# A change to a kernel

A Trainium2 kernel in Tile for eight cores. Each change is traced through the code before it is run; then its result is given, and at the end why.

## The inputs

From the reference program:

~~~python
kernel_name = 'mk_seq_preln_d1_jaxref_r4_521079'
_drawn_inputs = setup_float32
def setup_float32(seed: int=0):
    np.random.seed(seed)
    _w = jnp.asarray
    def _L0_attn_setup():
        import jax, jax.numpy as jnp
        import numpy as np
        import math
        HIDDEN = 256
        HEADS = 16
        HEAD_DIM = HIDDEN // HEADS
        MAX_POS = 512
        BATCH = 2
        SEQ = 512
        key = jax.random.key(0)
        ks = jax.random.split(key, 8)
        s = 0.02
        return {'hidden_states': jax.random.normal(ks[0], (BATCH, SEQ, HIDDEN), jnp.float32), 'Wq': jax.random.normal(ks[1], (HIDDEN, HIDDEN), jnp.float32) * s, 'bq': jnp.zeros((HIDDEN,), jnp.float32), 'Wk': jax.random.normal(ks[2], (HIDDEN, HIDDEN), jnp.float32) * s, 'bk': jnp.zeros((HIDDEN,), jnp.float32), 'Wv': jax.random.normal(ks[3], (HIDDEN, HIDDEN), jnp.float32) * s, 'bv': jnp.zeros((HIDDEN,), jnp.float32), 'dist_emb': jax.random.normal(ks[4], (2 * MAX_POS - 1, HEAD_DIM), jnp.float32) * s}
    _L0_attn_in = _L0_attn_setup()
    def _L0_ffn_setup():
        import jax, jax.numpy as jnp
        import numpy as np
        TOP_K = 2
        key = jax.random.key(0)
        ks = jax.random.split(key, 7)
        B, L, D, H, E, S = (2, 512, 256, 128, 16, 512)
        s = lambda fan_in: (1.0 / np.sqrt(fan_in)).astype(np.float32)
        return {'x': jax.random.normal(ks[0], (B, L, D), jnp.float32), 'gate_w': jax.random.normal(ks[1], (E, D), jnp.float32) * s(D), 'w1': jax.random.normal(ks[2], (E, H, D), jnp.float32) * s(D), 'w2': jax.random.normal(ks[3], (E, D, H), jnp.float32) * s(H), 'sfc1': jax.random.normal(ks[4], (S, D), jnp.float32) * s(D), 'sfc2': jax.random.normal(ks[5], (S, D), jnp.float32) * s(D), 'sfc3': jax.random.normal(ks[6], (D, S), jnp.float32) * s(S)}
    _L0_ffn_in = _L0_ffn_setup()
    _d = {'L0_attn_hidden_states': _L0_attn_in['hidden_states'], 'L0_attn_Wq': _L0_attn_in['Wq'], 'L0_attn_bq': _L0_attn_in['bq'], 'L0_attn_Wk': _L0_attn_in['Wk'], 'L0_attn_bk': _L0_attn_in['bk'], 'L0_attn_Wv': _L0_attn_in['Wv'], 'L0_attn_bv': _L0_attn_in['bv'], 'L0_attn_dist_emb': _L0_attn_in['dist_emb'], 'L0_ffn_gate_w': _L0_ffn_in['gate_w'], 'L0_ffn_w1': _L0_ffn_in['w1'], 'L0_ffn_w2': _L0_ffn_in['w2'], 'L0_ffn_sfc1': _L0_ffn_in['sfc1'], 'L0_ffn_sfc2': _L0_ffn_in['sfc2'], 'L0_ffn_sfc3': _L0_ffn_in['sfc3']}
    _x0 = _d['L0_attn_hidden_states']
    _d['L0_attn_hidden_states'] = jax.random.normal(jax.random.fold_in(jax.random.key(0), 1), (8, 1024, 256), dtype=_x0.dtype)
    del _x0
    return _d
def setup_float32(seed=0):
    import zlib
    import numpy as np
    out = dict(_drawn_inputs(seed))
    spreads = {'L0_attn_bq': (0.0, 0.8), 'L0_attn_bk': (0.0, 0.8), 'L0_attn_bv': (0.0, 0.1)}
    factors = {'L0_attn_Wq': 3.877, 'L0_attn_Wk': 3.768, 'L0_attn_dist_emb': 8.0}
    for name, (base, spread) in spreads.items():
        noise = np.random.default_rng([zlib.crc32(name.encode()), seed]).standard_normal(out[name].shape)
        drawn = base * np.exp(spread * noise) if base else spread * noise
        out[name] = jnp.asarray(drawn.astype(out[name].dtype))
    for name, factor in factors.items():
        out[name] = (out[name] * factor).astype(out[name].dtype)
    return out
def setup_inputs():
    return {k: jnp.asarray(v).astype(jnp.bfloat16) for k, v in setup_float32(0).items()}
~~~

## The kernel

This version passes the check below. Parts that the changes do not touch are left out, as marked.

~~~python
import concourse.bass as bass
from concourse import mybir
BF = mybir.dt.bfloat16
F32 = mybir.dt.float32
F16 = mybir.dt.float16
A = mybir.AluOpType
AF = mybir.ActivationFunctionType
EPS = 1e-5
def input_shard_spec():
    return {"L0_attn_hidden_states": (("core_a", "core_b", "hbm"), None, None)}
def affine_band(nc, t, n, width, pattern_step):
    nc.gpsimd.memset(t, 1.0)
    nc.gpsimd.affine_select(out=t, in_=t, compare_op=A.is_ge, fill=0.0, base=0,
                            pattern=[[-width, n]], channel_multiplier=1)
    nc.gpsimd.affine_select(out=t, in_=t, compare_op=A.is_ge, fill=0.0, base=width - 1,
                            pattern=[[width, n]], channel_multiplier=-1)
def layernorm(nc, pool, dst, src, n):
    st = pool.tile([128, n, 6], F32, name="ln_st")
    mv = pool.tile([128, n, 2], F32, name="ln_mv")
    rs = pool.tile([128, n], F32, name="ln_rs")
    for i in range(n):
        nc.vector.bn_stats(st[:, i, :], src[:, i, :])
        nc.vector.bn_aggr(mv[:, i, :], st[:, i, :])
    ve = pool.tile([128, 2, n], F32, name="ln_ve")
    nc.gpsimd.memset(ve[:, 1, :], -0.5)
    nc.vector.tensor_scalar(ve[:, 0, :], mv[:, :, 1], EPS, None, op0=A.add)
    nc.gpsimd.tensor_tensor(rs[:], ve[:, 0, :], ve[:, 1, :], op=A.pow)
    for i in range(n):
        nc.vector.tensor_scalar(dst[:, i, :], src[:, i, :], mv[:, i, 0:1], rs[:, i:i + 1],
                                op0=A.subtract, op1=A.mult)
KE_MAX = 60.0
SUM_MIN = 1e-3
SUM_MAX = 1e26
def guarded_attention(tc, ident, mask, T1, T2, KM1, QTr, QT, KT, V, x_d, x2):
    nc = tc.nc
    def mm(o, l, r, start=True, stop=True):
        nc.tensor.matmul(o, l, r, start=start, stop=stop, skip_group_check=True)
    with tc.sbuf_pool(name="ga", bufs=1) as wp, tc.psum_pool(name="gps", bufs=1) as ps:
        with tc.For_i(0, 8) as i:
            qr = wp.tile([128, 16, 16], BF, name="qr")
            nc.vector.tensor_copy(qr[:], QTr[:, bass.ds(i * 16, 16), :])
            qt = wp.tile([128, 2, 128], BF, name="qt")
            nc.vector.tensor_copy(qt[:], QT[:, :, bass.ds(i * 128, 128)])
            t2 = wp.tile([128, 1144], BF, name="t2")
            nc.vector.tensor_copy(t2[:], T2[:, bass.ds(i * 128, 1144)])
            t1 = wp.tile([128, 1144], BF, name="t1")
            nc.vector.tensor_copy(t1[:], T1[:, bass.ds(896 - i * 128, 1144)])
            a = wp.tile([128, 16, 8, 16], BF, name="ga_q1")
            b = wp.tile([128, 2, 8, 128], BF, name="ga_q2")
# ... lines 50 to 52 left out
            sc = wp.tile([128, 8, 16, 128], F32, name="sc")
            for kb in range(8):
                for g in range(4):
                    kt = ps.tile([128, 4, 128], F32, name="gkt", bufs=2)
# ... lines 57 to 60 left out
                    sg = wp.tile([128, 4, 128], F32, name="gsg", bufs=2)
# ... lines 62 to 65 left out
                for g in range(4):
                    st = ps.tile([128, 512], F32, name="gst", bufs=2)
# ... lines 68 to 78 left out
            mx = wp.tile([128, 2048], F32, name="mx")
# ... lines 80 to 83 left out
            ma = wp.tile([128, 2048], BF, name="ma")
            nc.gpsimd.partition_all_reduce(ma[:], mx[:], 128, bass.bass_isa.ReduceOp.max)
            acc = ps.tile([128, 512], F32, name="gacc")
            for kb in range(8):
                s_v = sc[:, kb, :, :].rearrange("k h q -> k (h q)")
                nc.vector.tensor_tensor(s_v, s_v, ma[:], op=A.subtract)
                pr = wp.tile([128, 16, 128], BF, name="gp")
# ... lines 91 to 94 left out
            rc = wp.tile([128, 16], F32, name="grc")
            nc.vector.reciprocal(rc[:], av[:, :, 16])
            cx = wp.tile([128, 16, 16], F32, name="gcx")
            nc.vector.tensor_tensor(cx[:], av[:, :, 0:16], rc[:].unsqueeze(2).broadcast_to([128, 16, 16]), op=A.mult)
            xb = wp.tile([128, 1, 256], BF, name="gxb")
# ... lines 100 to 102 left out
def kernel(tc, ins, outs):
    nc = tc.nc
    x_d = ins["L0_attn_hidden_states"][0]
    out_d = outs[0]
    def mm(o, l, r, start=True, stop=True):
        nc.tensor.matmul(o, l, r, start=start, stop=stop, skip_group_check=True)
    with tc.sbuf_pool(name="const", bufs=1) as cp, tc.tile_pool(name="dr", bufs=1, space=bass.MemoryType.DRAM) as dpool:
        ident = cp.tile([128, 128], BF, name="ident")
        anti = cp.tile([128, 128], BF, name="anti")
        mask = cp.tile([128, 8], F32, name="mask")
        ones = cp.tile([1, 128], BF, name="ones")
        onef = cp.tile([128, 1], F32, name="onef")
        iota = cp.tile([128, 16], F32, name="iota")
        x2 = cp.tile([128, 8, 256], F32, name="x2")
        xT = cp.tile([128, 2, 1024], BF, name="xT")
        w1T = cp.tile([128, 2, 2048], BF, name="w1T")
        w2T = cp.tile([128, 1, 4096], BF, name="w2T")
        s1T = cp.tile([128, 2, 512], BF, name="s1T")
        s2T = cp.tile([128, 2, 512], BF, name="s2T")
        s3T = cp.tile([128, 4, 256], BF, name="s3T")
        gwT = cp.tile([128, 2, 16], BF, name="gwT")
        gd = dpool.tile([16, 1024], BF, name="gd")
        class Prep:
            def __init__(self, pool, blk):
                self.pool, self.blk = pool, blk
            def t(self, shape, dt, name):
                return self.pool.tile(shape, dt, name="pr_" + name, tag="pr_" + name, bufs=2)
            def norm_a(self):
                st = self.t([128, 6], F32, "st")
                nc.vector.bn_stats(st[:], x2[:, self.blk, :])
                self.mv = self.t([128, 2], F32, "mv")
                nc.vector.bn_aggr(self.mv[:], st[:])
            def norm_b(self):
                ve = self.t([128, 2], F32, "ve")
                nc.gpsimd.memset(ve[:, 1:2], -0.5)
                nc.vector.tensor_scalar(ve[:, 0:1], self.mv[:, 1:2], EPS, None, op0=A.add)
                self.rs = self.t([128, 1], F32, "rs")
                nc.gpsimd.tensor_tensor(self.rs[:], ve[:, 0:1], ve[:, 1:2], op=A.pow)
            def norm(self):
                self.norm_a()
                self.norm_b()
            def norm2(self):
                blk, mv, rs = self.blk, self.mv, self.rs
                xn = self.t([128, 256], BF, "xn")
                nc.vector.tensor_scalar(xn[:], x2[:, blk, :], mv[:, 0:1], rs[:], op0=A.subtract, op1=A.mult)
                self.xn = xn
            def turn(self):
                blk = self.blk
                nc.sync.dma_start_transpose(out=xT[:, :, blk * 128:(blk + 1) * 128], in_=self.xn[:])
            def logits(self, dst, fresh):
                blk = self.blk
                self.lg = dst
                for c in range(2):
                    mm(dst, xT[:, c, blk * 128:(blk + 1) * 128], gwT[:, c, :], start=(fresh and c == 0), stop=(c == 1))
            def gate_steps(self):
# ... lines 158 to 166 left out
                def a():
                    nc.gpsimd.memset(ds[:, 16:32], 0.0)
                    nc.vector.tensor_copy(lg[:], self.lg)
                    nc.vector.max(m8[:], lg[:])
                def b():
                    nc.vector.max_index(ix[:], m8[:], lg[:])
                    nc.vector.tensor_copy(xf[:], ix[:, 0:2])
                    nc.vector.tensor_tensor(w[:, 2:3], m8[:, 0:1], m8[:, 1:2], op=A.subtract)
                def c():
                    nc.scalar.activation(w[:, 3:4], w[:, 2:3], AF.Tanh, scale=0.5)
                def d():
                    nc.vector.tensor_scalar(w[:, 0:1], w[:, 3:4], 0.5, 0.5, op0=A.mult, op1=A.add)
                    nc.vector.tensor_scalar(w[:, 1:2], w[:, 3:4], -0.5, 0.5, op0=A.mult, op1=A.add)
                def e():
                    for k in range(2):
                        nc.vector.tensor_scalar(g2[:, k, :], iota[:], xf[:, k:k + 1], w[:, k:k + 1], op0=A.is_equal, op1=A.mult)
                def f():
                    nc.vector.tensor_tensor(ds[:, 0:16], g2[:, 0, :], g2[:, 1, :], op=A.add)
                def g():
                    for k in range(4):
                        nc.vector.transpose(dt[:, 32 * k:32 * k + 32], ds[32 * k:32 * k + 32, :])
                    nc.gpsimd.dma_start(out=gd[:, blk * 128:(blk + 1) * 128], in_=dt[0:16, :])
                return [a, b, c, d, e, f, g]
            def gates(self):
                for step in self.gate_steps():
                    step()
        with tc.sbuf_pool(name="att", bufs=1) as ap:
            T1 = ap.tile([128, 2048], BF, name="T1")
            T2 = ap.tile([128, 2048], BF, name="T2")
            KM1 = ap.tile([128, 128, 8, 16], BF, name="KM1")
            QTr = ap.tile([128, 128, 16], BF, name="QTr")
            QT = ap.tile([128, 2, 1024], BF, name="QT")
            KT = ap.tile([128, 2, 1024], BF, name="KT")
            V = ap.tile([128, 8, 16, 17], BF, name="V")
            KTr = ap.tile([128, 128, 16], BF, name="KTr")
            B2n = ap.tile([128, 16, 16], BF, name="B2n")
            bnd = ap.tile([128, 2], F32, name="bnd")
            okk = ap.tile([1, 1], F32, name="okk")
            den = ap.tile([128, 8, 16], F32, name="den")
            flag = ap.tile([1, 1], mybir.dt.int32, name="flag")
            with tc.sbuf_pool(name="attw", bufs=1) as wp, \
                    tc.psum_pool(name="psS", bufs=2) as psS, tc.psum_pool(name="psK", bufs=2) as psK, \
                    tc.psum_pool(name="psA", bufs=1) as psA:
                def slot(shape, name, dt=BF):
                    return wp.tile(shape, dt, name=name, tag="eKE", bufs=6)
                def bank2(shape, name, dt=F32):
                    return psS.tile(shape, dt, name=name, tag="st")
                def bank1(shape, name, k, dt=F32):
                    return psA.tile(shape, dt, name=name, tag=f"acc{k % 2}")
                WT = wp.tile([128, 3, 2, 256], BF, name="WT", tag="QM1", bufs=3)
                bias = wp.tile([1, 3, 256], BF, name="bias", tag="QM2", bufs=3)
                xx = slot([128, 2, 8, 256], "xx")
                x_sb, xn = xx[:, 0], xx[:, 1]
                for g in range(2):
                    nc.sync.dma_start(out=x_sb[:, 4 * g:4 * g + 4, :], in_=x_d.rearrange("(p j) c -> p j c", j=8)[:, 4 * g:4 * g + 4, :])
                E_d = ins["L0_attn_dist_emb"]
                nc.scalar.dma_start(out=B2n[:, 0:4, :], in_=E_d[511:1023, :].rearrange("(m p) d -> p m d", p=128))
                nc.scalar.dma_start(out=B2n[:, 4:11, :], in_=E_d[0:896, :].rearrange("(m p) d -> p m d", p=128))
                nc.scalar.dma_start(out=B2n[:, 12:16, :], in_=E_d[1022:1023, :].unsqueeze(1).broadcast_to([128, 4, 16]))
                nc.scalar.dma_start(out=B2n[:, 11, :], in_=E_d[1022:1023, :].broadcast_to([128, 16]))
                nc.scalar.dma_start(out=B2n[0:127, 11, :], in_=E_d[896:1023, :])
                for i in (1, 0, 2):
                    nc.gpsimd.dma_start(out=bias[:, i, :], in_=ins["L0_attn_b" + "qkv"[i]][:].unsqueeze(0))
                for i in (1, 0, 2):
                    nc.sync.dma_start_transpose(out=WT[:, i, :, :], in_=ins["L0_attn_W" + "qkv"[i]][:, :])
                nc.gpsimd.memset(ident[:], 0.0)
                nc.gpsimd.affine_select(out=ident[:], in_=ident[:], compare_op=A.not_equal, fill=1.0,
                                        base=0, pattern=[[-1, 128]], channel_multiplier=1)
                nc.gpsimd.memset(anti[:], 0.0)
                nc.gpsimd.affine_select(out=anti[:], in_=anti[:], compare_op=A.not_equal, fill=1.0,
                                        base=-127, pattern=[[1, 128]], channel_multiplier=1)
                affine_band(nc, mask[:], 8, 16, 0)
                nc.vector.memset(ones[:], 1.0)
                nc.vector.memset(onef[:], 1.0)
                nc.gpsimd.iota(iota[:], pattern=[[1, 16]], base=0, channel_multiplier=0, allow_small_or_imprecise_dtypes=True)
                BB = slot([16, 2, 2048], "BB")
                def table(rev):
                    for m4 in range(4):
                        tb = bank1([16, 512], "tb", m4)
                        for i in range(4):
                            m = 4 * m4 + i
                            mm(tb[:, i * 128:(i + 1) * 128], B2n[:, 15 - m if rev else m, :], anti[:] if rev else ident[:])
                        nc.scalar.copy(BB[:, int(rev), m4 * 512:(m4 + 1) * 512], tb[:])
                    for j in range(8):
                        if rev:
                            nc.gpsimd.dma_start(out=T1[16 * j:16 * j + 16, 0:2040], in_=BB[:, 1, 8 - j:8 - j + 2040])
                        else:
                            nc.sync.dma_start(out=T2[16 * j:16 * j + 16, 0:2040], in_=BB[:, 0, 7 - j:7 - j + 2040])
                table(False)
                layernorm(nc, wp, xn, x_sb, 8)
                xnT = slot([128, 2, 1024], "xnT")[:]
                xnTj = xnT.rearrange("h c (p j) -> h c j p", j=8)
                for c in range(2):
                    for g in range(2):
                        tp = bank1([128, 4, 128], "tp", g, BF)
                        for j in range(4):
                            nc.tensor.transpose(tp[:, j, :], xn[:, 4 * g + j, c * 128:(c + 1) * 128], ident[:])
                        if c == 0:
                            nc.vector.tensor_copy(xnTj[:, c, 4 * g:4 * g + 4, :], tp[:])
                        else:
                            nc.scalar.copy(xnTj[:, c, 4 * g:4 * g + 4, :], tp[:])
                QKn = slot([128, 2, 16, 8, 16], "QKn")
                def natural(i):
                    for g in range(2):
                        q = bank2([128, 4, 256], "nat")
                        for j in range(4):
                            mm(q[:, j, :], ones[0:1, 0:128], bias[:, i, :], start=(j % 2 == 0), stop=False)
                            for c in range(2):
                                mm(q[:, j, :], xnTj[:, c, 4 * g + j, :], WT[:, i, c, :], start=False, stop=(c == 1))
                        dst = QKn[:, i, :, 4 * g:4 * g + 4, :]
                        src = q[:].rearrange("p j (h d) -> p h j d", d=16)
                        if g == 0:
                            nc.scalar.copy(dst, src)
                        else:
                            nc.vector.tensor_copy(dst, src)
                def byrow(i, dst):
                    for h8 in range(2):
                        tp = bank2([128, 8, 128], "tp", BF)
                        for h in range(8):
                            nc.tensor.transpose(tp[:, h, :], QKn[:, i, h8 * 8 + h, :, :].rearrange("p j d -> p (j d)"), ident[:])
                        if h8 == 0:
                            nc.scalar.copy(dst[:, :, 0:8], tp[:].rearrange("r h p -> r p h"))
                        else:
                            nc.vector.tensor_copy(dst[:, :, 8:16], tp[:].rearrange("r h p -> r p h"))
                def km_mask(k0, k1):
                    for j in range(8):
                        nc.vector.tensor_scalar(KM1[:, 16 * k0:16 * k1, j, :], KTr[:, 16 * k0:16 * k1, :], mask[:, j:j + 1], None, op0=A.mult)
                qm1, qm2 = {}, {}
                def prep_jobs(s, both=True):
                    def q1(j):
                        if j == 0:
                            qm1[s] = wp.tile([128, 16, 8, 16], BF, name="QM1", tag="QM1", bufs=3)
                        nc.vector.tensor_scalar(qm1[s][:, :, j, :], QTr[:, 16 * s:16 * s + 16, :], mask[:, j:j + 1], None, op0=A.mult)
                    def q2(j):
                        if j == 0:
                            qm2[s] = wp.tile([128, 2, 8, 128], BF, name="QM2", tag="QM2", bufs=3)
                        o, i = qm2[s][:, :, j, :], QT[:, :, 128 * s:128 * s + 128]
                        if both:
                            nc.scalar.mul(o, i, mask[:, j:j + 1])
                        else:
                            nc.vector.tensor_scalar(o, i, mask[:, j:j + 1], None, op0=A.mult)
                    if both:
                        return [lambda j=j: q1(j) for j in range(8)], [lambda j=j: q2(j) for j in range(8)]
                    return [lambda f=f, j=j: f(j) for f in (q1, q2) for j in range(8)]
                def prep_q1(s):
                    for f in prep_jobs(s, False)[:8]:
                        f()
                def prep_q2(s):
                    for f in prep_jobs(s, False)[8:]:
                        f()
                natural(1)
                byrow(1, KTr)
                km_mask(0, 1)
                natural(0)
                table(True)
                def transposed(i, dst, sc, co, hf, k):
                    q = bank1([128, 512], "qt", k)
                    mm(q[:], bias[:, i, co * 128:(co + 1) * 128], ones[0:1, 0:1].broadcast_to([1, 512]), start=True, stop=False)
                    for c in range(2):
                        mm(q[:], WT[:, i, c, co * 128:(co + 1) * 128], xnT[:, c, hf * 512:(hf + 1) * 512], start=False, stop=(c == 1))
                    if k == 0:
                        nc.scalar.mul(dst[:, co, hf * 512:(hf + 1) * 512], q[:], sc)
                    else:
                        nc.vector.tensor_scalar(dst[:, co, hf * 512:(hf + 1) * 512], q[:], sc, None, op0=A.mult)
                def values(kb2):
                    q = bank1([128, 2, 256], "v", kb2)
                    for kk in range(2):
                        kb = 2 * kb2 + kk
                        mm(q[:, kk, :], ones[0:1, 0:128], bias[:, 2, :], start=(kk == 0), stop=False)
                        for c in range(2):
                            mm(q[:, kk, :], xnT[:, c, kb * 128:(kb + 1) * 128], WT[:, 2, c, :], start=False, stop=(c == 1))
                    src = q[:].rearrange("p k (h d) -> p k h d", d=16)
                    if kb2 % 2 == 0:
                        nc.scalar.copy(V[:, 2 * kb2:2 * kb2 + 2, :, 0:16], src)
                    else:
                        nc.vector.tensor_copy(V[:, 2 * kb2:2 * kb2 + 2, :, 0:16], src)
                eKE = {}
                def summed(c, kb):
                    return kb % 2 == 1 and (c, kb) not in ((0, 1), (3, 7))
                def ke_half(c, kb, u, hh):
                    g = summed(c, kb)
                    dt = F16 if g else BF
                    if u == 0 and hh == 0:
                        eKE[c, kb] = slot([128, 16, 256], "eKE", dt)
                    dst = eKE[c, kb]
                    kt = psK.tile([128, 2, 256], F32, name="kt")
                    for i in range(2):
                        p = 16 * kb + 4 * u + 2 * hh + i
                        x0 = 256 * c + 1016 - 8 * p
                        mm(kt[:, i, :], KM1[:, p, :, :].rearrange("r j h -> r (j h)"), T2[:, x0:x0 + 256])
                    sg = wp.tile([128, 2, 256], dt, name="sg", tag="sg", bufs=10)
                    if g and hh == 1 and u % 2 == 1:
                        nc.scalar.copy(sg[:], kt[:])
                    elif g:
                        nc.vector.tensor_copy(sg[:], kt[:])
                    else:
                        nc.scalar.activation(sg[:], kt[:], AF.Exp)
                    for i in range(2):
                        pl = 4 * u + 2 * hh + i
                        eng = nc.sync if i % 2 == 0 else nc.gpsimd
                        eng.dma_start(out=dst[8 * pl:8 * pl + 8, :, :].rearrange("k h q -> k (h q)"), in_=sg[:, i, :])
                def ke_pair(n, hh):
                    c, m, u = units[n]
                    ke_half(c, 2 * m, u, hh)
                    ke_half(c, 2 * m + 1, u, hh)
                acc = {}
                pt = {}
                def s_unit(c, kb, u):
                    sub, ul = u // 2, u % 2
                    st = psS.tile([128, 2, 512], F32, name="st")
                    for b in range(2):
                        bank = st[:, b, :].rearrange("k (h p j) -> k h p j", h=16, j=8)
                        for pp_ in range(4):
                            pl = 8 * u + 4 * b + pp_
                            p = 32 * c + pl
                            x0 = 1016 - 8 * p + 128 * kb
                            mm(bank[:, :, pp_, :], T1[:, x0:x0 + 128],
                               qm1[2 * c + sub][:, pl - 16 * sub, :, :].rearrange("r j h -> r h j"), start=(pp_ == 0), stop=False)
                        for cc in range(2):
                            ql = 64 * u + 32 * b
                            mm(st[:, b, cc * 256:(cc + 1) * 256], KT[:, cc, kb * 128:(kb + 1) * 128],
                               qm2[2 * c + sub][:, cc, :, ql - 128 * sub:ql - 128 * sub + 32], start=False, stop=(cc == 1))
                    s_v = st[:].rearrange("k b (h q) -> k b h q", h=16)
                    def views():
                        if ul == 0:
                            pt[c, kb, sub] = wp.tile([128, 16, 128], BF, name="p", tag="p", bufs=4)
                        return (pt[c, kb, sub][:, :, 64 * ul:64 * ul + 64].rearrange("k h (b q) -> k b h q", b=2),
                                eKE[c, kb][:, :, 64 * u:64 * u + 64].rearrange("k h (b q) -> k b h q", b=2))
                    if summed(c, kb):
                        def first():
                            e_v = eKE[c, kb][:, :, 64 * u:64 * u + 64].rearrange("k h (b q) -> k b h q", b=2)
                            nc.vector.tensor_tensor(s_v, s_v, e_v, op=A.add)
                        def second():
                            p_v, e_v = views()
                            nc.scalar.activation(p_v, s_v, AF.Exp)
                    else:
                        eS = wp.tile([128, 2, 16, 32], BF, name="eS", tag="eS", bufs=2)
                        def first():
                            nc.scalar.activation(eS[:].rearrange("k b h q -> k (b h q)"), st[:].rearrange("k b n -> k (b n)"), AF.Exp)
                        def second():
                            p_v, e_v = views()
                            nc.vector.tensor_tensor(p_v, eS[:], e_v, op=A.mult)
                    return first, second
                def pv(n, c, kb, sub):
                    if kb == 0:
                        acc[c, sub] = psA.tile([128, 512], F32, name=f"acc{sub}", tag=f"acc{sub}")
                    for h in range(16):
                        mm(acc[c, sub][:, h * 17:(h + 1) * 17], pt[c, kb, sub][:, h, :], V[:, kb, h, :],
                           start=(kb == 0 and h == 0), stop=(kb == 7))
                    if kb == 7:
                        finish(n + 1, c, sub)
                later = []
                def finish(n, c, sub):
                    blk = 2 * c + sub
                    av = acc[c, sub][:, 0:272].rearrange("q (h e) -> q h e", e=17)
                    rc = wp.tile([128, 16], F32, name="rc", tag="rc", bufs=2)
                    cx = wp.tile([128, 16, 16], F32, name="cx", tag="cx", bufs=2)
                    pr = Prep(wp, blk)
                    def a():
                        nc.vector.tensor_copy(den[:, blk, :], av[:, :, 16])
                        if blk == 7:
                            check_sums()
                        nc.vector.reciprocal(rc[:], av[:, :, 16])
                    def b():
                        nc.vector.tensor_tensor(cx[:], av[:, :, 0:16], rc[:].unsqueeze(2).broadcast_to([128, 16, 16]), op=A.mult)
                    def d():
                        nc.vector.tensor_tensor(x2[:, blk, :], cx[:].rearrange("q h d -> q (h d)"), xb[blk][:], op=A.add)
                    t = 2 * n
                    steps = [(t, a), (t + 1, b), (t + 2, d)]
                    if c < 3:
                        steps += [(t + 3, pr.norm_a), (t + 4, pr.norm_b), (t + 6, pr.norm2), (t + 8, pr.turn),
                                  (t + 15, lambda: pr.logits(acc[c + 1, sub][:, 272:288], False))]
                        for k, at in enumerate((16, 17, 19, 20, 21, 22, 23)):
                            steps.append((t + at, lambda k=k: pr.gs[k]()))
                        steps.append((t + 15.5, lambda: setattr(pr, "gs", pr.gate_steps())))
                    later.extend(steps)
                def check_sums():
                    lo = wp.tile([128, 8, 16], F32, name="lo")
                    nc.vector.tensor_scalar(lo[:], den[:], SUM_MIN, None, op0=A.is_ge)
                    nc.vector.scalar_tensor_tensor(lo[:], den[:], SUM_MAX, lo[:], op0=A.is_le, op1=A.mult)
                    ok = wp.tile([128, 1], F32, name="ok")
                    nc.vector.tensor_reduce(ok[:], lo[:], axis=mybir.AxisListType.XY, op=A.min)
                    cnt = psS.tile([1, 1], F32, name="cnt", tag="st")
                    mm(cnt[:], ok[:], onef[:])
                    nc.vector.tensor_scalar(flag[:], cnt[:], okk[:], 127.5, op0=A.mult, op1=A.is_lt)
                def ke_bound(t0):
                    ab = wp.tile([128, 16, 16], F32, name="ab")
                    sse = wp.tile([128, 16], F32, name="sse")
                    sk = wp.tile([128, 3, 4], F32, name="sk")
                    mx = wp.tile([1, 2], F32, name="bmx")
                    X = mybir.AxisListType.X
                    steps = [lambda: nc.vector.scalar_tensor_tensor(ab[:], B2n[:], -1.0, B2n[:], op0=A.mult, op1=A.max),
                             lambda: nc.vector.tensor_reduce(sse[:], ab[:], axis=X, op=A.add),
                             lambda: nc.vector.tensor_reduce(bnd[:, 1:2], sse[:], axis=X, op=A.max)]
                    for g in range(4):
                        kg = KTr[:, 32 * g:32 * g + 32, :].rearrange("r p h -> r (p h)")
                        steps.append(lambda g=g, kg=kg: nc.vector.tensor_reduce(sk[:, 0, g:g + 1], kg, axis=X, op=A.max))
                        steps.append(lambda g=g, kg=kg: nc.vector.tensor_reduce(sk[:, 1, g:g + 1], kg, axis=X, op=A.min))
                    steps += [lambda: nc.vector.tensor_scalar(sk[:, 2, :], sk[:, 1, :], -1.0, None, op0=A.mult),
                              lambda: nc.vector.tensor_tensor(sk[:, 0, :], sk[:, 0, :], sk[:, 2, :], op=A.max),
                              lambda: nc.vector.tensor_reduce(bnd[:, 0:1], sk[:, 0, :], axis=X, op=A.max)]
                    for k in range(2):
                        pad = wp.tile([128, 32], F32, name="bpad", bufs=2)
                        row = wp.tile([32, 128], F32, name="brow")
                        nc.gpsimd.memset(pad[:], 0.0)
                        steps.append(lambda k=k, pad=pad: nc.vector.tensor_copy(pad[:, 0:1], bnd[:, k:k + 1]))
                        def turn(pad=pad, row=row):
                            for g in range(4):
                                nc.vector.transpose(row[:, 32 * g:32 * g + 32], pad[32 * g:32 * g + 32, :])
                        steps.append(turn)
                        steps.append(lambda k=k, row=row: nc.vector.tensor_reduce(mx[:, k:k + 1], row[0:1, :], axis=X, op=A.max))
                    steps += [lambda: nc.vector.tensor_tensor(okk[:], mx[:, 0:1], mx[:, 1:2], op=A.mult),
                              lambda: nc.vector.tensor_scalar(okk[:], okk[:], KE_MAX, None, op0=A.is_le)]
                    for k, f in enumerate(steps):
                        later.append((t0 + k, f))
                units = [(c, m, u) for c in range(4) for m in range(4) for u in range(4)]
                LEAD = 6
                xb = {}
                with tc.manual_schedule(engines={mybir.EngineType.PE, mybir.EngineType.Activation, mybir.EngineType.SP, mybir.EngineType.DVE}):
                    nc.gpsimd.memset(V[:], 1.0)
                    ke_half(0, 0, 0, 0)
                    ke_half(0, 0, 0, 1)
                    byrow(0, QTr)
                    km_mask(1, 2)
                    ke_half(0, 0, 1, 0)
                    ke_half(0, 0, 1, 1)
                    prep_q1(0)
                    transposed(0, QT, 1.0, 0, 0, 0)
                    transposed(0, QT, 1.0, 1, 0, 1)
                    ke_half(0, 0, 2, 0)
                    ke_half(0, 0, 2, 1)
                    ke_half(0, 0, 3, 0)
                    ke_half(0, 0, 3, 1)
                    transposed(1, KT, 0.25, 0, 0, 0)
                    transposed(1, KT, 0.25, 1, 0, 1)
                    prep_q2(0)
                    for u in range(4):
                        ke_half(0, 1, u, 0)
                        ke_half(0, 1, u, 1)
                    km_mask(2, 4)
                    values(0)
                    values(1)
                    for n in (4, 5):
                        ke_pair(n, 0)
                        ke_pair(n, 1)
                    prep_q1(1)
                    prep_q2(1)
                    extra = [lambda: (values(2), values(3), km_mask(4, 6)),
                             lambda: (transposed(1, KT, 0.25, 0, 1, 0), transposed(1, KT, 0.25, 1, 1, 1),
                                      transposed(0, QT, 1.0, 0, 1, 0), transposed(0, QT, 1.0, 1, 1, 1)),
                             lambda: km_mask(6, 8)]
                    pend = []
                    wl = [(gwT[:], ins["L0_ffn_gate_w"][:, :]), (s1T[:], ins["L0_ffn_sfc1"][:, :]),
                          (s2T[:], ins["L0_ffn_sfc2"][:, :]), (s3T[:], ins["L0_ffn_sfc3"][:, :])]
                    for e in range(0, 16, 4):
                        wl.append((w1T[:, :, e * 128:(e + 4) * 128], ins["L0_ffn_w1"][e:e + 4, :, :].rearrange("e h d -> (e h) d")))
                        wl.append((w2T[:, :, e * 256:(e + 4) * 256], ins["L0_ffn_w2"][e:e + 4, :, :].rearrange("e d h -> (e d) h")))
                    def run_later(n):
                        later.sort(key=lambda e: e[0])
                        while later and later[0][0] <= n:
                            later.pop(0)[1]()
                    before = []
                    jobs1, jobs2 = [], []
                    for n, (c, m, u) in enumerate(units):
                        it = 4 * m + u
                        more = n + LEAD < len(units)
                        if more:
                            ke_pair(n + LEAD, 0)
                        for f in before:
                            f()
                        run_later(2 * n + 1)
                        if c < 3 and it == 4:
                            jobs1, jobs2 = prep_jobs(2 * c + 2)
                        if c < 3 and it == 14:
                            jobs1, jobs2 = prep_jobs(2 * c + 3)
                        k1 = 2 * (it % 2) if 4 <= it < 14 else 4 * (it % 2)
                        k2 = 2 * (1 - it % 2) if 4 <= it < 14 else 3 - 2 * (it % 2)
                        for f in jobs1[:k1]:
                            f()
                        jobs1 = jobs1[k1:]
                        f1, f2 = s_unit(c, 2 * m, u)
                        if more:
                            ke_pair(n + LEAD, 1)
                        f1()
                        g1, g2 = s_unit(c, 2 * m + 1, u)
                        g1()
                        before = [g2, f2]
                        if u % 2 == 1:
                            pend += [(n + 1, c, 2 * m, u // 2), (n + 2, c, 2 * m + 1, u // 2)]
                        while pend and pend[0][0] <= n:
                            pv(n, *pend.pop(0)[1:])
                        if extra:
                            extra.pop(0)()
                        for f in jobs2[:k2]:
                            f()
                        jobs2 = jobs2[k2:]
                        if it == 10:
                            for sub in range(2):
                                b = 2 * c + sub
                                xb[b] = wp.tile([128, 256], BF, name="xb", tag="xb", bufs=4)
                                nc.sync.dma_start(out=xb[b][:], in_=x_d[b * 128:(b + 1) * 128, :])
                        if n == 8:
                            ke_bound(17)
                        if n >= 8 and n % 2 == 0 and wl:
                            o, w = wl.pop(0)
                            nc.sync.dma_start_transpose(out=o, in_=w)
                    for f in before:
                        f()
                    while pend:
                        run_later(2 * n + 3)
                        pv(n, *pend.pop(0)[1:])
                    run_later(10 ** 6)
            unsafe = nc.values_load(flag[0:1, 0:1], min_val=0, max_val=1)
            with tc.If(unsafe == 1):
                guarded_attention(tc, ident, mask, T1, T2, KM1, QTr, QT, KT, V, x_d, x2)
                with tc.sbuf_pool(name="gprep", bufs=1) as gp, tc.psum_pool(name="gprep_ps", bufs=2) as gps:
                    for blk in range(6):
# ... lines 584 to 587 left out
                        lg = gps.tile([128, 16], F32, name="glg")
                        pr.logits(lg[:], True)
                        pr.gates()
        with tc.sbuf_pool(name="ffn", bufs=1) as fp, tc.psum_pool(name="fps", bufs=1) as ps:
            pieces = [(0, 512), (512, 384), (896, 128)]
            Gs = [fp.tile([128, 16, n], BF, name=f"G{t0}") for t0, n in pieces]
            def load_gates(i):
                t0, n = pieces[i]
                for e4 in range(4):
                    nc.sync.dma_start(out=Gs[i][:, 4 * e4:4 * e4 + 4, :],
                                      in_=gd[4 * e4:4 * e4 + 4, t0:t0 + n].unsqueeze(0).broadcast_to([128, 4, n]))
            load_gates(0)
            every = [fp.tile([128, 8, n * 2], BF, name=f"every{t0}") for t0, n in pieces]
            with tc.collective(replica_groups=[list(range(8))], shared_outs=[e[:] for e in every], sems=3) as cc:
                for i, (t0, n) in enumerate(pieces):
                    nt = n // 128
                    ts = slice(t0, t0 + n)
                    G = Gs[i]
                    ys = [ps.tile([128, 2, 256], F32, name=f"y{k}", tag=f"y{k}", bufs=2 - k) for k in range((nt + 1) // 2)]
                    def down(first, last, v, w):
                        for t4 in range(nt):
                            mm(ys[t4 // 2][:, t4 % 2, :], v[:, t4 * 128:(t4 + 1) * 128], w,
                               start=(first and t4 % 2 == 0), stop=last)
                    def up(wt, s, tag, bufs):
                        a = ps.tile([128, n], F32, name=tag, tag=tag, bufs=bufs)
                        for c in range(2):
                            mm(a[:], wt[:, c, s * 128:(s + 1) * 128], xT[:, c, ts], start=(c == 0), stop=(c == 1))
                        return a
                    def silu(a):
                        u = fp.tile([128, n], BF, name="u", tag="u", bufs=4)
                        nc.scalar.activation(u[:], a[:], AF.Silu)
                        return u
                    pend = []
                    for s in range(20):
                        if i == 0 and s == 4:
                            for blk in (6, 7):
# ... lines 624 to 626 left out
                                tp = ps.tile([128, 2, 128], BF, name="tp", tag="hB")
# ... lines 628 to 630 left out
                                lg = ps.tile([128, 16], F32, name="lg", tag="hB")
# ... lines 632 to 635 left out
                        if s < 4:
                            u = silu(up(s1T, s, "hA", 4))
                            b = up(s2T, s, "hB", 1)
                            v = fp.tile([128, n], BF, name="v", tag="v", bufs=4)
                            nc.vector.tensor_tensor(v[:], u[:], b[:], op=A.mult)
                            w = s3T[:, s, :]
                        else:
                            e = s - 4
                            u = silu(up(w1T, e, "hA", 4))
                            v = fp.tile([128, n], BF, name="v", tag="v", bufs=4)
# ... lines 646 to 652 left out
                    yo = fp.tile([128, nt, 256], BF, name=f"yo{t0}")
# ... lines 654 to 664 left out
~~~

## The check

Each version is built for the chip and then run in the instruction-level simulator with its race detector on. The run must end, and the outputs must be finite and agree with the reference within bounds. A version can fail by a data race, a semaphore race, a deadlock, NaN or inf, wrong values, a read of memory that it has not written, or a refusal by the build. The simulator fills memory that was never written with NaN and refuses most reads of bytes that still belong to an earlier tile. Tile gives a tile its slot at its first write; tiles of one tag take their slots in the order in which the code first writes them, while other ready work may be reordered; a deadlock over slots is found when the kernel is built.

## Change 1, to the kernel above

~~~diff
--- before.py
+++ after.py
@@ -225,10 +225,14 @@
                 nc.scalar.dma_start(out=B2n[:, 12:16, :], in_=E_d[1022:1023, :].unsqueeze(1).broadcast_to([128, 4, 16]))
                 nc.scalar.dma_start(out=B2n[:, 11, :], in_=E_d[1022:1023, :].broadcast_to([128, 16]))
                 nc.scalar.dma_start(out=B2n[0:127, 11, :], in_=E_d[896:1023, :])
+                bcol = wp.tile([128, 2, 2], BF, name="bcol")
+                bcf = wp.tile([128, 2, 2], F32, name="bcf")
                 for i in (1, 0, 2):
                     nc.gpsimd.dma_start(out=bias[:, i, :], in_=ins["L0_attn_b" + "qkv"[i]][:].unsqueeze(0))
                 for i in (1, 0, 2):
                     nc.sync.dma_start_transpose(out=WT[:, i, :, :], in_=ins["L0_attn_W" + "qkv"[i]][:, :])
+                for i in (0, 1):
+                    nc.gpsimd.dma_start(out=bcol[:, i, :], in_=ins["L0_attn_b" + "qk"[i]][:].rearrange("(c p) -> p c", p=128))
                 nc.gpsimd.memset(ident[:], 0.0)
                 nc.gpsimd.affine_select(out=ident[:], in_=ident[:], compare_op=A.not_equal, fill=1.0,
                                         base=0, pattern=[[-1, 128]], channel_multiplier=1)
@@ -254,6 +258,8 @@
                             nc.sync.dma_start(out=T2[16 * j:16 * j + 16, 0:2040], in_=BB[:, 0, 7 - j:7 - j + 2040])
                 table(False)
                 layernorm(nc, wp, xn, x_sb, 8)
+                for i in range(2):
+                    nc.vector.tensor_scalar(bcf[:, i, :], bcol[:, i, :], (1.0, 0.25)[i], None, op0=A.mult)
                 xnT = slot([128, 2, 1024], "xnT")[:]
                 xnTj = xnT.rearrange("h c (p j) -> h c j p", j=8)
                 for c in range(2):
@@ -266,8 +272,8 @@
                         else:
                             nc.scalar.copy(xnTj[:, c, 4 * g:4 * g + 4, :], tp[:])
                 QKn = slot([128, 2, 16, 8, 16], "QKn")
-                def natural(i):
-                    for g in range(2):
+                def natural(i, gs=(0, 1)):
+                    for g in gs:
                         q = bank2([128, 4, 256], "nat")
                         for j in range(4):
                             mm(q[:, j, :], ones[0:1, 0:128], bias[:, i, :], start=(j % 2 == 0), stop=False)
@@ -292,7 +298,7 @@
                     for j in range(8):
                         nc.vector.tensor_scalar(KM1[:, 16 * k0:16 * k1, j, :], KTr[:, 16 * k0:16 * k1, :], mask[:, j:j + 1], None, op0=A.mult)
                 qm1, qm2 = {}, {}
-                def prep_jobs(s, both=True):
+                def prep_jobs(s, act=range(8)):
                     def q1(j):
                         if j == 0:
                             qm1[s] = wp.tile([128, 16, 8, 16], BF, name="QM1", tag="QM1", bufs=3)
@@ -301,33 +307,35 @@
                         if j == 0:
                             qm2[s] = wp.tile([128, 2, 8, 128], BF, name="QM2", tag="QM2", bufs=3)
                         o, i = qm2[s][:, :, j, :], QT[:, :, 128 * s:128 * s + 128]
-                        if both:
+                        if j in act:
                             nc.scalar.mul(o, i, mask[:, j:j + 1])
                         else:
                             nc.vector.tensor_scalar(o, i, mask[:, j:j + 1], None, op0=A.mult)
-                    if both:
-                        return [lambda j=j: q1(j) for j in range(8)], [lambda j=j: q2(j) for j in range(8)]
-                    return [lambda f=f, j=j: f(j) for f in (q1, q2) for j in range(8)]
+                    return [lambda j=j: q1(j) for j in range(8)], [lambda j=j: q2(j) for j in range(8)]
                 def prep_q1(s):
-                    for f in prep_jobs(s, False)[:8]:
+                    for f in prep_jobs(s, ())[0]:
                         f()
                 def prep_q2(s):
-                    for f in prep_jobs(s, False)[8:]:
+                    for f in prep_jobs(s, (0, 2, 4))[1]:
                         f()
                 natural(1)
                 byrow(1, KTr)
                 km_mask(0, 1)
-                natural(0)
                 table(True)
-                def transposed(i, dst, sc, co, hf, k):
-                    q = bank1([128, 512], "qt", k)
-                    mm(q[:], bias[:, i, co * 128:(co + 1) * 128], ones[0:1, 0:1].broadcast_to([1, 512]), start=True, stop=False)
+                def transposed(i, dst, sc, co, hf, k, q=None):
+                    if q is None:
+                        q = bank1([128, 512], "qt", k)[:]
                     for c in range(2):
-                        mm(q[:], WT[:, i, c, co * 128:(co + 1) * 128], xnT[:, c, hf * 512:(hf + 1) * 512], start=False, stop=(c == 1))
+                        mm(q, WT[:, i, c, co * 128:(co + 1) * 128], xnT[:, c, hf * 512:(hf + 1) * 512], start=(c == 0), stop=(c == 1))
+                    o = dst[:, co, hf * 512:(hf + 1) * 512]
                     if k == 0:
-                        nc.scalar.mul(dst[:, co, hf * 512:(hf + 1) * 512], q[:], sc)
+                        nc.scalar.activation(o, q, AF.Identity, bias=bcf[:, i, co:co + 1], scale=sc)
                     else:
-                        nc.vector.tensor_scalar(dst[:, co, hf * 512:(hf + 1) * 512], q[:], sc, None, op0=A.mult)
+                        nc.vector.tensor_scalar(o, q, sc, bcf[:, i, co:co + 1], op0=A.mult, op1=A.add)
+                def transposed_pair(i, dst, sc, hf):
+                    q = bank2([128, 2, 512], "qt2")
+                    for co in range(2):
+                        transposed(i, dst, sc, co, hf, co, q[:, co, :])
                 def values(kb2):
                     q = bank1([128, 2, 256], "v", kb2)
                     for kk in range(2):
@@ -478,43 +486,41 @@
                     steps += [lambda: nc.vector.tensor_tensor(okk[:], mx[:, 0:1], mx[:, 1:2], op=A.mult),
                               lambda: nc.vector.tensor_scalar(okk[:], okk[:], KE_MAX, None, op0=A.is_le)]
                     for k, f in enumerate(steps):
-                        later.append((t0 + k, f))
+                        later.append((t0 + k // 3, f))
                 units = [(c, m, u) for c in range(4) for m in range(4) for u in range(4)]
                 LEAD = 6
                 xb = {}
                 with tc.manual_schedule(engines={mybir.EngineType.PE, mybir.EngineType.Activation, mybir.EngineType.SP, mybir.EngineType.DVE}):
                     nc.gpsimd.memset(V[:], 1.0)
-                    ke_half(0, 0, 0, 0)
-                    ke_half(0, 0, 0, 1)
+                    def ke(kb, u):
+                        ke_half(0, kb, u, 0)
+                        ke_half(0, kb, u, 1)
+                    ke(0, 0)
+                    natural(0, (0,))
+                    km_mask(1, 2)
+                    natural(0, (1,))
+                    ke(0, 1)
                     byrow(0, QTr)
-                    km_mask(1, 2)
-                    ke_half(0, 0, 1, 0)
-                    ke_half(0, 0, 1, 1)
-                    prep_q1(0)
+                    ke(0, 2)
                     transposed(0, QT, 1.0, 0, 0, 0)
                     transposed(0, QT, 1.0, 1, 0, 1)
-                    ke_half(0, 0, 2, 0)
-                    ke_half(0, 0, 2, 1)
-                    ke_half(0, 0, 3, 0)
-                    ke_half(0, 0, 3, 1)
+                    ke(0, 3)
+                    prep_q1(0)
                     transposed(1, KT, 0.25, 0, 0, 0)
                     transposed(1, KT, 0.25, 1, 0, 1)
+                    ke(1, 0)
+                    ke(1, 1)
                     prep_q2(0)
-                    for u in range(4):
-                        ke_half(0, 1, u, 0)
-                        ke_half(0, 1, u, 1)
+                    values(0)
+                    ke(1, 2)
+                    ke(1, 3)
                     km_mask(2, 4)
-                    values(0)
-                    values(1)
-                    for n in (4, 5):
-                        ke_pair(n, 0)
-                        ke_pair(n, 1)
-                    prep_q1(1)
-                    prep_q2(1)
-                    extra = [lambda: (values(2), values(3), km_mask(4, 6)),
-                             lambda: (transposed(1, KT, 0.25, 0, 1, 0), transposed(1, KT, 0.25, 1, 1, 1),
-                                      transposed(0, QT, 1.0, 0, 1, 0), transposed(0, QT, 1.0, 1, 1, 1)),
-                             lambda: km_mask(6, 8)]
+                    q11, q21 = prep_jobs(1, (0, 2, 4, 6))
+                    extra = {0: [lambda: values(1), lambda: values(2), *q11, *q21[:4]],
+                             1: [lambda: values(3), *q21[4:], lambda: km_mask(4, 6)],
+                             3: [lambda: km_mask(6, 7), lambda: transposed_pair(1, KT, 0.25, 1)], 4: [lambda: km_mask(7, 8), lambda: transposed_pair(0, QT, 1.0, 1)]
+}
+                    todo = iter(range(4, 64))
                     pend = []
                     wl = [(gwT[:], ins["L0_ffn_gate_w"][:, :]), (s1T[:], ins["L0_ffn_sfc1"][:, :]),
                           (s2T[:], ins["L0_ffn_sfc2"][:, :]), (s3T[:], ins["L0_ffn_sfc3"][:, :])]
@@ -529,9 +535,10 @@
                     jobs1, jobs2 = [], []
                     for n, (c, m, u) in enumerate(units):
                         it = 4 * m + u
-                        more = n + LEAD < len(units)
+                        nk = next(todo, None)
+                        more = nk is not None
                         if more:
-                            ke_pair(n + LEAD, 0)
+                            ke_pair(nk, 0)
                         for f in before:
                             f()
                         run_later(2 * n + 1)
@@ -546,7 +553,7 @@
                         jobs1 = jobs1[k1:]
                         f1, f2 = s_unit(c, 2 * m, u)
                         if more:
-                            ke_pair(n + LEAD, 1)
+                            ke_pair(nk, 1)
                         f1()
                         g1, g2 = s_unit(c, 2 * m + 1, u)
                         g1()
@@ -555,8 +562,12 @@
                             pend += [(n + 1, c, 2 * m, u // 2), (n + 2, c, 2 * m + 1, u // 2)]
                         while pend and pend[0][0] <= n:
                             pv(n, *pend.pop(0)[1:])
-                        if extra:
-                            extra.pop(0)()
+                        for f in extra.get(n, []):
+                            f()
+                        if n in (1, 2):
+                            k = next(todo)
+                            ke_pair(k, 0)
+                            ke_pair(k, 1)
                         for f in jobs2[:k2]:
                             f()
                         jobs2 = jobs2[k2:]
@@ -565,8 +576,8 @@
                                 b = 2 * c + sub
                                 xb[b] = wp.tile([128, 256], BF, name="xb", tag="xb", bufs=4)
                                 nc.sync.dma_start(out=xb[b][:], in_=x_d[b * 128:(b + 1) * 128, :])
-                        if n == 8:
-                            ke_bound(17)
+                        if n == 56:
+                            ke_bound(115)
                         if n >= 8 and n % 2 == 0 and wl:
                             o, w = wl.pop(0)
                             nc.sync.dma_start_transpose(out=o, in_=w)
~~~

### Trace

1. The hunks in order.
 - Hunk 1: new tiles `bcol` (BF) and `bcf` (F32), each [128,2,2], in `attw`; two gpsimd DMAs fill `bcol` from bq and bk.
 - Hunk 2: `bcf[:, i, :]` = `bcol` times 1.0 or 0.25 on DVE.
 - Hunk 3: `natural` takes a list of groups.
 - Hunk 4: `prep_jobs` takes the set of j that run on ACT. `natural(0)` leaves the place before `table(True)`. `transposed` drops its bias matmul and adds `bcf` on evacuation. `transposed_pair` uses one two-bank tile of tag "st".
 - Hunk 5: `ke_bound` steps are packed three per time. The prologue is reordered; `extra` becomes a dict keyed by n; `todo` yields units 4 to 63.
 - Hunks 6 to 8: ke units come from `todo`, with an additional pair at n = 1 and 2.
 - Hunk 9: `ke_bound(115)` is called at n = 56.

2. Operands of the new bias. `rearrange("(c p) -> p c", p=128)` puts channel 128c+p at partition p, column c. `transposed` writes output channel co*128+p to partition p, and takes `bcf[:, i, co:co + 1]`: matching. i=0 is q in "qk"[i], in `WT` and in `bcf`; i=1 is k. For k the result is 0.25*q + 0.25*b, equal to the former 0.25*(q+b). The ACT form `scale*in+bias` is what the Trainium skill gives for ACTIVATE, with a [128,1] pointer bias; identity appears in every table set. DVE takes an immediate and an fp32 [P,1] pointer, with one PSUM tensor input. Both are legal, and bf16 output goes to SBUF.

3. The `bcol` DMA. Its source has a last step of 128 elements, so it becomes one descriptor per 2-byte element, 256 in all over two DMAs with 128 partitions outermost. The skill's DMA rules call this slow, not wrong. Whether the builder objects to it cannot be read from the code, so a small doubt stays. Both columns of both i are written before the `bcf` read, which Tile orders on gpsimd's DMA.

4. Does the first matmul still clear? `start=(c == 0)` now opens the bank, and c=1 accumulates. In `transposed_pair`, `q[:, co, :]` is 512 fp32, exactly one bank, so the start for co=1 leaves bank 0 alone. ACT reads bank 0 and DVE bank 1. PSUM use: "st" 2x2 banks, kt 2, acc 2: eight, unchanged.

5. Space. Const comes to about 35776 bytes, att 62816. In attw: eKE 49152, QM1 and QM2 24576, sg 10240, eS 4096, p 16384, and small tiles about 9500. That is about 212600 of about 212800 (about 208 KiB), with gate tiles partly left out and so only estimated. The growth is 64 bytes if each tile pads to 32. The total remains below by the estimate; it cannot be formed exactly.

6. Acc banks. `values(0..3)` use acc0/acc1, the last at n=1. `pv` first writes acc0 at n=2 and acc1 at n=4. `transposed_pair` at n=3 and 4 uses "st", so no stale bank1 request lands after an open accumulation.

7. Order of producers. KM1: `km_mask(1,2)` precedes `ke(1,0)`; (2,4) precedes unit 4 at n=0; (4,6) at n=1 precedes unit 8 at the end of n=2; (6,7) and (7,8) at n=3 and 4 precede unit 12 at n=6. KT half 1 comes at n=3, read at n=8. QT half 1 comes at n=4; s=2 and 3 read columns 256 to 511, and s=4 starts at n=20. `qm1[1]` is complete at n=0 and `qm2[1]` at n=1, both first read at n=2 (sub=1). V blocks 2 to 7 are done by n=1. `byrow(0)` follows both groups of `natural(0)`. Every read has its writer earlier.

8. QM tags, three slots. WT is now read until the end of n=4. `qm1[2]` is first written at n=5, since k1 = 2*(4%2) = 0 at n=4. `bias` is last read by `values(3)` at n=1; `qm2[2]` starts at n=4. No new wait runs backwards here.

9. Tag eKE, six slots: xx, BB, xnT, QKn, eKE00, eKE01. Units 4 to 7 bring eKE02 and eKE03, which take finished slots among xx, BB and QKn. Unit 8, at the end of n=2, brings eKE04 and eKE05, yet xnT is read until the `transposed_pair` of n=4. Can this close a cycle? Slots come from a free pool. The dead tiles xx, BB and QKn give three slots for eKE02, eKE03 and eKE04. eKE05 finds none: xnT and eKE00 to eKE03 are live. Its DMA on SP waits.

10. What must run while SP waits? The stuck sg tiles are unit 8's kb5 half 0 (1), unit 8's half 1 (3 in total), unit 9 at n=3 (7), and unit 10's half 0 at n=4 (9). `bufs=10` holds nine. Next comes `before`: g2 reads eKE01, f2 reads eKE00, both for n=3, and both are last reads. Neither needs a stuck DMA, since kb 0 and 1 were filled in the prologue. These DVE mults release a slot, eKE05 takes it, SP moves, and the sg tiles of unit 10's half 1 find room. The kt banks are freed by the sg copies, which have slots up to here.

11. Would a fixed rotation alter that? eKE04 would then hold out for xnT itself; ten sg tiles would be stuck before unit 10's half 1, ACT would stop ahead of f1 of n=4, both "st" slots would stay held and `transposed_pair` could not start: a deadlock. The free-pool allocation avoids this; the margin is real but narrow.

12. Supplies of later units. `todo` gives 4; 5, 6; 7, 8; 9; then n+6, ending with 63 at n=57. Reads of kb2/3 at n=4 need units 4 to 7, issued by n=2 ahead of the stuck DMA. Unit 12 at n=6 needs two slots: xnT and the other of eKE00/01 are released by the end of n=4. Steady state is as before.

13. `ke_bound` at n=56 has 22 steps at times 115 to 122, run by n=61 (time 123). `sort` on the key is stable, so packed steps keep their order, and `brow` with one buffer is reused only after its reduce. `check_sums` runs in `a` at t=128 and reads `okk` after it. KTr and B2n are unchanged by then. The left-out part of `gate_steps` is not touched.

14. Weighing. No wrong index, missing writer or bank conflict was found. The riskiest access is eKE05's first write while xnT is live; it is closed by `before` at n=4 freeing eKE00/01 with nine of ten sg tiles held. Remaining doubts are the slot policy, the element-wise DMA and the thin SBUF margin. The forecast is a pass, with a build deadlock the likeliest alternative.

Verdict before the run: it passes the check (chance of passing: 77 in 100).

### Result

The version passed the check.

## Why change 1 passed

A near version deadlocked:

~~~text
concourse.bass_interp.DeadlockException: Deadlock detected!
Tile pr_ve_3503 (needed by I-3504, InstMemset from kernel.py::137) is waiting for a slot of tag 'pr_ve' (without tag= or offset=, a tile's tag is its name) of pool 'attw' (bufs=2); all of that tag's slots are held by pr_ve_2140, pr_ve_2310.
Tile pr_ds_4005 (needed by I-4007, InstMemset from kernel.py::168) is waiting for a slot of tag 'pr_ds' (without tag= or offset=, a tile's tag is its name) of pool 'attw' (bufs=2); all of that tag's slots are held by pr_ds_2645, pr_ds_2821.
[cut]
~~~

From that version to this one:

~~~diff
--- before.py
+++ after.py
@@ -519,7 +519,6 @@
                     extra = {0: [lambda: values(1), lambda: values(2), *q11, *q21[:4]],
                              1: [lambda: values(3), *q21[4:], lambda: km_mask(4, 6)],
-                             3: [lambda: km_mask(6, 7)], 4: [lambda: km_mask(7, 8)],
-                             5: [lambda: transposed_pair(1, KT, 0.25, 1)],
-                             17: [lambda: transposed_pair(0, QT, 1.0, 1)]}
+                             3: [lambda: km_mask(6, 7), lambda: transposed_pair(1, KT, 0.25, 1)], 4: [lambda: km_mask(7, 8), lambda: transposed_pair(0, QT, 1.0, 1)]
+}
                     todo = iter(range(4, 64))
                     pend = []
~~~

The tight place is `WT`, which holds one of three slots of tag "QM1" (`tag="QM1", bufs=3`) beside `qm1[0]` and `qm1[1]`, both needed well past n = 5 (n = 13 and n = 15). `qm1[2]` is first written at n = 5: `prep_jobs(2)` is made at `it == 4`, but `k1 = 2 * (it % 2)` is 0 there. That DVE write needs `WT` released. The lines `3: [..., transposed_pair(1, KT, 0.25, 1)]` and `4: [..., transposed_pair(0, QT, 1.0, 1)]` put the last `WT` reads at n = 4, ahead of it on the scheduled engines. `xnT` is last read there too.

The near version read `WT` at n = 5, after that iteration's `jobs1`, and again at n = 17. DVE stops at n = 5 on `qm1[2]`. PE cannot reach n = 17: kb 3's `first`, a DVE add, holds one "st" slot, and the n = 5 `transposed_pair`, whose second half DVE evacuates, holds the other. The rule, read from the code: an ordered write waits for a slot whose remaining reader stands behind it.

The printed entries name only `pr_ve` and `pr_ds`, Pool memsets short of slots; they are likely downstream, since Pool is outside `manual_schedule` and runs ahead. The QM1 entry is likely in the cut part.

On a chip. No chip run of this version is shown, and a pass in the simulator leaves that open.

The trace in hindsight. Step 8 decided it: it has `WT` read "until the end of n=4" and `qm1[2]` first written at n = 5, which is the order the near version broke. Step 14 ranked eKE05 riskier; the near run does not show that one.

False steps:
- Step 3, "256 in all over two DMAs": each bias has 256 elements, so 512.
- Step 1, "Hunk 9": `ke_bound(115)` stands in the tenth hunk, because the fourth and fifth were merged.

The pass settles the build's acceptance of the element-wise DMA, the SBUF fit and the eKE wait. Step 5's small-tile figure rested on left-out lines. Step 11's fixed rotation is not run.

To carry over. When late work is moved under a manual schedule, list every tile it still reads that shares a tag with later tiles, here `WT` in "QM1" and `xnT` in "eKE". Check that its last read does not depend on the first write that needs that slot, or on work held behind that write.
